# A change to a kernel

A Trainium2 kernel in raw Bass. Each change is traced through the code before it is run; then its result is given, and at the end why.

## The inputs

From the reference program:

~~~python
kernel_name = 'mk_perceiver_d1_seqx_r8_b7f3fa'
~~~

The reference program's inputs, by name, type and shape:

~~~text
x: float32 [16, 64, 128]
ctx_1024: float32 [16, 1601, 128]
L0_xattn_Wq: float32 [128, 128]
L0_xattn_bq: float32 [128]
L0_xattn_Wk: float32 [128, 128]
L0_xattn_bk: float32 [128]
L0_xattn_Wv: float32 [128, 128]
L0_xattn_bv: float32 [128]
L0_xattn_Wo: float32 [128, 128]
L0_xattn_bo: float32 [128]
L0_attn_ln1_w: float32 [128]
L0_attn_ln1_b: float32 [128]
L0_attn_ln2_w: float32 [128]
L0_attn_ln2_b: float32 [128]
L0_attn_in_proj_w: float32 [644, 128]
L0_attn_conv_w: float32 [384, 4]
L0_attn_conv_b: float32 [384]
L0_attn_dt_bias: float32 [4]
L0_attn_A_log: float32 [4]
L0_attn_D_param: float32 [4]
L0_attn_norm_w: float32 [256]
L0_attn_out_proj_w: float32 [128, 256]
L0_attn_fc_w: float32 [512, 128]
L0_attn_fc_b: float32 [512]
L0_attn_proj_w: float32 [128, 512]
L0_attn_proj_b: float32 [128]
L0_ffn_centroid: float32 [8, 128]
L0_ffn_Wg: float32 [8, 128, 342]
L0_ffn_bg: float32 [8, 342]
L0_ffn_W1: float32 [8, 128, 342]
L0_ffn_b1: float32 [8, 342]
L0_ffn_W2: float32 [8, 342, 128]
L0_ffn_b2: float32 [8, 128]
~~~

## The kernel

This version passes the check below. Parts that the changes do not touch are left out, as marked.

~~~python
from contextlib import ExitStack
import concourse.bass as bass
from concourse import mybir
ALU = mybir.AluOpType
ACT = mybir.ActivationFunctionType
AX = mybir.AxisListType
F32 = mybir.dt.float32
BF16 = mybir.dt.bfloat16
P = 128
B, LQ, LK = 16, 64, 1601
H, HD = 16, 8
T = B * LQ
NT = T // P
EPS = 1e-5
G = 4
GH = H // G
TERM = 3 * GH * HD
NK = (LK + P - 1) // P
CH = 401
LKP = NK * P
LKS = 1632
VW, VH = GH * HD + 2, GH - 1
NPROB, NSCORE, NSLOT = 4, 3, 3
PREFETCH = 3
V_BK, V_BQ, V_LN1W, V_LN1B, V_LN2W, V_LN2B = 0, 1, 5, 6, 7, 8
V_CW, V_CB, V_D, V_NW, V_FCB = 9, 21, 24, 26, 28
NV = 32
R_BV, R_BO, R_PB, R_ALOG, R_DTB = 0, 128, 256, 384, 388
NR = 392
MH = 4
E, NH, HT = 8, 3, 114
DT_LAST = 15
def keys_of(k):
    return min(P, LK - k * P)
def ring_order():
    order = [("x", 0, 0), ("q", 0, 0), ("q", 1, 0), ("k", 0, 0), ("k", 0, 1), ("q", 2, 0), ("q", 3, 0)]
    for i in range(-2, B):
        if i + 2 < B:
            order += [("v", i + 2, half) for half in range(2)]
        if 0 <= i + 1 < B:
            order += [("m", i + 1, u) for u in range(16)] + [("t", i + 1, 0)]
        if i + PREFETCH < B:
            order += [("k", i + PREFETCH, half) for half in range(2)]
    return order
RING = {what: n for n, what in enumerate(ring_order())}
BY_ACT = ("x", "k")
# ... lines 47 to 50 left out
EMPTIED = {what: emptied(what) for what in ring_order()}
HOLDERS = ring_order()
def attention(nc, A, keep):
    with ExitStack() as ctx:
        def sb(name, shape, dt=F32):
            return ctx.enter_context(nc.sbuf_tensor(name, shape, dt))
        def pb(name, shape, dt=F32):
            return ctx.enter_context(nc.psum_tensor(name, shape, dt))
        def sem(name):
            return ctx.enter_context(nc.semaphore(name))
        wq = sb("wq", [P, G, P])
# ... lines 62 to 66 left out
        bq_lo = sb("bq_lo", [P, G])
# ... lines 68 to 74 left out
        q_terms = sb("q_terms", [P, G, T], BF16)
# ... lines 76 to 79 left out
        k_hi = sb("k_hi", [P, LKS], BF16)
        k_lo = sb("k_lo", [P, LKS], BF16)
        k_stack = sb("k_stack", [P, NSLOT, G, LKS], BF16)
        q_cur = sb("q_cur", [P, NSLOT, G, GH, LQ], BF16)
        values = sb("values", [P, NSLOT, NK, G * VW])
        probs = sb("probs", [P, NPROB, H * LQ])
        half_max = sb("half_max", [P, 8, 2])
        row_max = sb("row_max", [P, 16])
        shift_hi = sb("shift_hi", [16, P], BF16)
        shift = sb("shift", [16, P], BF16)
        wide = pb("wide", [P, 2, 1024])
        score = pb("score", [P, NSCORE, 512])
        sums = pb("sums", [P, 512])
        s_x = sem("s_x")
        s_const = sem("s_const")
        s_wkv = sem("s_wkv")
        s_later = sem("s_later")
        s_ctx = [sem(f"s_ctx{i}") for i in range(2)]
        s_one = sem("s_one")
        s_wsplit = sem("s_wsplit")
        s_memset = sem("s_memset")
        s_init = sem("s_init")
        s_stat = sem("s_stat")
        s_sqrt = sem("s_sqrt")
# ... lines 104 to 107 left out
        s_qhigh = sem("s_qhigh")
# ... lines 109 to 111 left out
        s_wide = sem("s_wide")
        s_by_act = sem("s_by_act")
        s_by_dve = sem("s_by_dve")
# ... lines 115 to 118 left out
        s_qcur = sem("s_qcur")
        s_rowmax = sem("s_rowmax")
        s_neg = sem("s_neg")
        s_shift = sem("s_shift")
        s_shin = sem("s_shin")
        s_score = sem("s_score")
        s_exp = sem("s_exp")
        s_pv = sem("s_pv")
        s_sums = sem("s_sums")
        N_STACK = 3 * 16
        block = ctx.enter_context(nc.Block())
        def half_free(e, what):
            n = RING[what]
            if n >= 2:
                by_act, count = EMPTIED[HOLDERS[n - 2]]
                e.wait_ge(s_by_act if by_act else s_by_dve, count)
            return n % 2
        def filled(e, what):
            e.wait_ge(s_wide, RING[what] + 1)
            return RING[what] % 2
        def stacks_of(b):
            return s_stack[b % NSLOT], N_STACK * (b // NSLOT + 1)
        @block.sync
        def _(sp):
            sp.dma_start(keep.x[:], A["x"].rearrange("(t p) d -> p t d", p=P)).then_inc(s_x, 16)
            sp.dma_start(wkv[:], A["wkv"]).then_inc(s_wkv, 16)
            for b in range(2):
                sp.dma_start(ctx_in[:, b, :], A["ctx"][:, b, :]).then_inc(s_ctx[b], 16)
            for to, of in ((keep.iota, A["iota"]), (keep.wo, A["wo"]), (keep.win, A["win"]), (keep.wout, A["wout"]),
                           (keep.wfc, A["wfc"]), (keep.wproj, A["wproj"])):
                sp.dma_start(to[:], of).then_inc(s_later, 16)
            sp.dma_start(keep.rows[:], A["rows"].to_broadcast([P, NR])).then_inc(s_later, 16)
            def load(b):
                sp.wait_ge(s_split, b - 1)
                sp.dma_start(ctx_in[:, b % 2, :], A["ctx"][:, b, :]).then_inc(s_ctx[b % 2], 16)
            def stack(b):
                n, done = b % NSLOT, s_stack[b % NSLOT]
                if b >= NSLOT:
                    sp.wait_ge(s_score, 2 * NK * (b - NSLOT + 1))
                else:
                    sp.wait_ge(s_memset, b + 1)
                if b == 0:
                    sp.wait_ge(s_khi0, 2)
                else:
                    sp.wait_ge(s_khi, b)
                for t in range(2):
                    sp.dma_start(k_stack[32 * t:32 * t + 32, n, :, :], k_hi[:, :]).then_inc(done, 16)
                sp.wait_ge(s_klo, b + 1)
                sp.dma_start(k_stack[64:96, n, :, :], k_lo[:, :]).then_inc(done, 16)
            def put_shift(b):
                sp.wait_ge(s_qcur, GH * (b + 1))
                sp.wait_ge(s_shift, b + 1)
                sp.dma_start(q_cur[TERM:TERM + 2, b % NSLOT].rearrange("p g h q -> p (g h q)"),
                             shift[:, :]).then_inc(s_shin, 16)
            for i in range(-3, B):
                if i + 5 < B:
                    load(i + 5)
                if 0 <= i + 2 < B:
                    stack(i + 2)
                if 0 <= i + 1 < B:
                    put_shift(i + 1)
            sp.wait_ge(s_later, 7 * 16)
        @block.gpsimd
        def _(pool):
            def clear_stack(n):
                pool.memset(k_stack[:, n, :, :], 1.0).then_inc(s_memset, 1)
            pool.memset(one[:], 1.0).then_inc(s_one, 1)
            pool.wait_ge(s_one, 1)
            clear_stack(0)
            pool.wait_ge(s_wkv, 16)
            pool.tensor_tensor(wkv_hi[:], wkv[:], one[:].unsqueeze(2).to_broadcast([P, 2, P]),
                               ALU.mult).then_inc(s_wsplit, 1)
            pool.wait_ge(s_wsplit, 1)
            pool.tensor_tensor(wkv_lo[:], wkv[:], wkv_hi[:], ALU.subtract).then_inc(s_wsplit, 1)
            def split(b):
                n = b % 2
                pool.wait_ge(s_ctx[n], 16 * (b // 2 + 1))
                if b >= 2:
                    pool.wait_ge(s_wide, 1 + max(RING["v", b - 2, 1], RING["k", b - 2, 1]))
                if b:
                    pool.tensor_tensor(ctx_hi[:, n, 0:LK], ctx_in[:, n, :], one[:].to_broadcast([P, LK]),
                                       ALU.mult).then_inc(s_splithi, 1)
                    pool.wait_ge(s_splithi, b)
                else:
                    pool.wait_ge(s_first, 1)
                pool.tensor_tensor(ctx_lo[:, n, 0:LK], ctx_in[:, n, :], ctx_hi[:, n, 0:LK],
                                   ALU.subtract).then_inc(s_split, 1)
            def split_keys(b):
                pool.wait_ge(s_by_act, EMPTIED["k", b, 1][1])
                if b:
                    pool.wait_ge(*stacks_of(b - 1))
                    pool.tensor_tensor(k_hi[:, 0:LK], k_full[:, 0:LK], one[:].to_broadcast([P, LK]),
                                       ALU.mult).then_inc(s_khi, 1)
                    pool.wait_ge(s_khi, b)
                else:
                    pool.wait_ge(s_khi0, 2)
                pool.tensor_tensor(k_lo[:, 0:LK], k_full[:, 0:LK], k_hi[:, 0:LK], ALU.subtract).then_inc(s_klo, 1)
            def lay_queries(b):
                if b >= NSLOT:
                    pool.wait_ge(s_score, 2 * NK * (b - NSLOT + 1))
                if b == 0:
                    pool.wait_ge(s_by_dve, EMPTIED["q", G - 1, 0][1])
                for r in range(GH):
                    pool.tensor_scalar(q_cur[:, b % NSLOT, :, r, :], q_terms[:, :, LQ * b:LQ * b + LQ],
                                       keep.marks[:, r:r + 1], None, ALU.mult).then_inc(s_qcur, 1)
            split(0)
            clear_stack(1)
            split(1)
            for i in range(-2, B):
                if i == -2:
                    split_keys(0)
                    clear_stack(2)
                if i + 2 < B:
                    lay_queries(i + 2)
                if 1 <= i + 2 < B:
                    split_keys(i + 2)
                if i + 4 < B:
                    split(i + 4)
        @block.tensor
        def _(pe):
            def product3(out, lhs_hi, lhs_lo, rhs_hi, rhs_lo):
                pe.matmul(out, lhs_hi, rhs_hi, start=True, stop=False)
                pe.matmul(out, lhs_hi, rhs_lo, start=False, stop=False)
                return pe.matmul(out, lhs_lo, rhs_hi, start=False, stop=True)
            def queries(g):
                w = half_free(pe, ("q", g, 0))
                for h in range(2):
                    pe.wait_ge(s_xtc, h + 1)
                    last = pe.matmul(wide[:, w, 512 * h:512 * h + 512], wq[:, g, :], xnT[:, 512 * h:512 * h + 512],
                                     start=True, stop=True)
                last.then_inc(s_wide, 1)
            def keys(b, half):
                n, w = b % 2, half_free(pe, ("k", b, half))
                if half == 0:
                    pe.wait_ge(s_split, b + 1)
                for c in range(2):
                    at = CH * (2 * half + c)
                    last = product3(wide[:, w, 512 * c:512 * c + CH], wkv_hi[:, 0, :], wkv_lo[:, 0, :],
                                    ctx_hi[:, n, at:at + CH], ctx_lo[:, n, at:at + CH])
                last.then_inc(s_wide, 1)
            def vals(b, half):
                n, w = b % 2, half_free(pe, ("v", b, half))
                for k in range(7 * half, 7 + 6 * half):
                    at = P * (k - 7 * half)
                    ks = slice(k * P, k * P + P)
                    last = product3(wide[:, w, at:at + P], ctx_hi[:, n, ks], ctx_lo[:, n, ks],
                                    wkv_hi[:, 1, :], wkv_lo[:, 1, :])
                last.then_inc(s_wide, 1)
            def maxima(b, u):
                g, pair, part = u // 4, u // 2 % 2, u % 2
                n, w = b % NSLOT, half_free(pe, ("m", b, u))
                if u == 0:
                    pe.wait_ge(*stacks_of(b))
                    pe.wait_ge(s_qcur, GH * (b + 1))
                for c in range(2):
                    at = min(CH * (2 * part + c), LK - CH)
                    last = pe.matmul(wide[:, w, 512 * c:512 * c + CH],
                                     q_cur[0:TERM, n, g, 2 * pair:2 * pair + 2].rearrange("p h q -> p (h q)"),
                                     k_stack[0:TERM, n, g, at:at + CH], start=True, stop=True)
                last.then_inc(s_wide, 1)
            def turn_max(b):
                w = half_free(pe, ("t", b, 0))
                pe.wait_ge(s_rowmax, b + 1)
                pe.matmul(wide[0:16, w, 0:P], row_max[:, :], nident[:], start=True, stop=True).then_inc(s_wide, 1)
            def scores(b, k):
                n, m = b % NSLOT, keys_of(k)
                if k == 0:
                    pe.wait_ge(s_shin, 16 * (b + 1))
                for u in range(2):
                    unit = 2 * (NK * b + k) + u
                    if unit >= NSCORE:
                        pe.wait_ge(s_exp, unit - NSCORE + 1)
                    for g in (2 * u, 2 * u + 1):
                        last = pe.matmul(score[0:m, unit % NSCORE, 256 * (g % 2):256 * (g % 2) + 256],
                                         k_stack[:, n, g, k * P:k * P + m],
                                         q_cur[:, n, g].rearrange("p h q -> p (h q)"), start=True, stop=True)
                    last.then_inc(s_score, 1)
            def sum_values(b, k):
                n, m, slot = b % NSLOT, keys_of(k), (NK * b + k) % NPROB
                if k == 0:
                    pe.wait_ge(s_by_dve, EMPTIED["v", b, 1][1])
                    if b:
                        pe.wait_ge(s_sums, b)
                pe.wait_ge(s_exp, 2 * (NK * b + k) + 2)
                for c, (first, heads) in enumerate(((0, VH), (VH, 1))):
                    for g in range(G):
                        q = (GH * g + first) * LQ
                        last = pe.matmul(sums[32 * g:32 * g + 32, first * LQ:(first + heads) * LQ],
                                         values[0:m, n, k, VW * g + 2 * c:VW * g + 2 * c + 32],
                                         probs[0:m, slot, q:q + heads * LQ],
                                         start=(k == 0 and c == 0), stop=(k == NK - 1), skip_group_check=True)
                last.then_inc(s_pv, 1)
            pe.wait_ge(s_const, 16 * 5)
            for t in range(NT):
# ... lines 313 to 318 left out
            pe.wait_ge(s_wsplit, 2)
            pe.wait_ge(s_init, 3)
            keys(0, 0)
            keys(0, 1)
            queries(2)
            queries(3)
            pe.wait_ge(s_by_dve, EMPTIED["q", G - 1, 0][1])
            for i in range(-2, B):
                work, more = i >= 0, 0 <= i + 1 < B
                for k in range(NK):
                    if k == 0 and i + 2 < B:
                        vals(i + 2, 0)
                        vals(i + 2, 1)
                    if work:
                        scores(i, k)
                    if more and k < 11:
                        maxima(i + 1, k + (k + 1) // 2)
                    if work and k:
                        sum_values(i, k - 1)
                    if more and k < 10 and k % 2 == 0:
                        maxima(i + 1, k + k // 2 + 1)
                    if more and k == 11:
                        turn_max(i + 1)
                    if k >= 11 and i + PREFETCH < B:
                        keys(i + PREFETCH, k - 11)
                if work:
                    sum_values(i, NK - 1)
        @block.scalar
        def _(act):
            for to, of in ((keep.ident, A["ident"]), (keep.marks, A["marks"]), (keep.vecs, A["vecs"]), (wq, A["wq"]),
                           (nident, A["nident"])):
                act.dma_start(to[:], of).then_inc(s_const, 16)
            act.wait_ge(s_stat, 2 * NT + 2)
            nc.scalar.activation(rstd[:], rstd[:], ACT.Sqrt).then_inc(s_sqrt, 1)
            act.wait_ge(s_ctx[0], 16)
            nc.scalar.copy(ctx_hi[:, 0, 0:LK], ctx_in[:, 0, :]).then_inc(s_first, 1)
            act.wait_ge(s_xt, 1)
            nc.scalar.copy(xnT[:, 0:512], wide[:, 0, 0:512]).then_inc(s_xtc, 1)
            filled(act, ("x", 0, 0))
            nc.scalar.copy(xnT[:, 512:1024], wide[:, 0, 512:1024]).then_inc(s_xtc, 1)
            act.wait_ge(s_const, 16 * 5)
            act.wait_ge(s_bq, 1)
            act.wait_ge(s_xtc, 2)
            act.sem_inc(s_by_act, 1)
            def query_high(g):
                w = filled(act, ("q", g, 0))
                if g >= 2:
                    act.wait_ge(s_by_dve, EMPTIED["q", g - 2, 0][1])
                nc.scalar.activation(q_high[:, g % 2, :].rearrange("p (h c) -> p h c", h=2),
                                     wide[:, w, :].rearrange("p (h c) -> p h c", h=2), ACT.Identity,
                                     bias=bq_lo[:, g:g + 1], scale=keep.marks[:, GH:GH + 1]).then_inc(s_qhigh, 1)
            def keys_out(b, half):
                w = filled(act, ("k", b, half))
                src = wide[:, w, :].rearrange("p (c k) -> p c k", c=2)[:, :, 0:CH]
                if b == 0:
                    nc.scalar.activation(k_hi[:, 2 * CH * half:2 * CH * half + 2 * CH].rearrange(
                        "p (c k) -> p c k", c=2), src, ACT.Identity,
                        bias=keep.vecs[:, V_BK:V_BK + 1]).then_inc(s_khi0, 1)
                elif half == 0:
                    act.wait_ge(s_klo, b)
                nc.scalar.activation(k_full[:, 2 * CH * half:2 * CH * half + 2 * CH].rearrange(
                    "p (c k) -> p c k", c=2), src, ACT.Identity,
                    bias=keep.vecs[:, V_BK:V_BK + 1]).then_inc(s_by_act, 1)
            query_high(0)
            query_high(1)
            act.wait_ge(s_init, 5)
            keys_out(0, 0)
            keys_out(0, 1)
            query_high(2)
            query_high(3)
            nc.scalar.activation(bq_exp[:], bq_lo[:], ACT.Exp)
            for i in range(-2, B):
                for k in range(NK):
                    m, step = keys_of(k), NK * i + k
                    if i >= 0:
                        for u in range(2):
                            act.wait_ge(s_score, 2 * step + u + 1)
                            if u == 0 and step >= NPROB:
                                act.wait_ge(s_pv, step - NPROB + 1)
                            nc.scalar.activation(probs[0:m, step % NPROB, 512 * u:512 * u + 512],
                                                 score[0:m, (2 * step + u) % NSCORE, :], ACT.Exp,
                                                 scale=HD ** -0.5).then_inc(s_exp, 1)
                    if k >= 11 and i + PREFETCH < B:
                        keys_out(i + PREFETCH, k - 11)
        @block.vector
        def _(dve):
            dve.memset(values[:].rearrange("p n k (g c) -> p (n k g) c", c=VW)[:, :, 0:VW:VW - 1],
                       1.0).then_inc(s_init, 1)
            for buf in (ctx_hi, ctx_lo):
                dve.memset(buf[:, :, LK:LKP], 0.0).then_inc(s_init, 1)
            for buf in (k_hi, k_lo):
                dve.memset(buf[:, LK:LKS], 0.0).then_inc(s_init, 1)
            dve.wait_ge(s_x, 16)
            for t in range(NT):
                dve.bn_stats(stats[:, t, :], keep.x[:, t, :]).then_inc(s_stat, 1)
            for t in range(NT):
                dve.wait_ge(s_stat, t + 1)
                dve.bn_aggr(mean_var[:, t, :], stats[:, t, :]).then_inc(s_stat, 1)
            dve.wait_ge(s_stat, 2 * NT)
            dve.tensor_scalar(rstd[:], mean_var[:, :, 1], EPS, None, ALU.add).then_inc(s_stat, 1)
            dve.wait_ge(s_stat, 2 * NT + 1)
            dve.reciprocal(rstd[:], rstd[:]).then_inc(s_stat, 1)
            dve.wait_ge(s_const, 16 * 5)
            dve.tensor_scalar(bq_lo[:], keep.vecs[:, V_BQ:V_BQ + G], keep.marks[:, GH:GH + 1], None,
                              ALU.mult).then_inc(s_bq, 1)
            dve.wait_ge(s_sqrt, 1)
            for t in range(NT):
                dve.tensor_scalar(xn[:, t, :], keep.x[:, t, :], mean_var[:, t, 0:1], rstd[:, t:t + 1],
                                  ALU.subtract, ALU.mult).then_inc(s_xn, 1)
            for g in range(G):
                w = filled(dve, ("q", g, 0))
                dve.wait_ge(s_qhigh, g + 1)
                dve.scalar_tensor_tensor(out=q_terms[:, g, :], in0=wide[:, w, :],
                                         scalar=keep.vecs[:, V_BQ + g:V_BQ + g + 1], in1=q_high[:, g % 2, :],
                                         op0=ALU.add, op1=ALU.subtract).then_inc(s_by_dve, 1)
            def vals_out(b, half):
                w, nk = filled(dve, ("v", b, half)), 7 - half
                if half == 0 and b >= NSLOT:
                    dve.wait_ge(s_pv, NK * (b - NSLOT + 1))
                src = wide[:, w, 0:P * nk].rearrange("p (k g c) -> p k g c", k=nk, g=G)
                dst = values[:, b % NSLOT, 7 * half:7 * half + nk, :].rearrange("p k (g c) -> p k g c", g=G)
                dve.tensor_copy(dst[:, :, :, 1:VW - 1], src).then_inc(s_by_dve, 1)
            def maximum(b, u):
                w = filled(dve, ("m", b, u))
                dve.tensor_reduce(half_max[:, u // 2, u % 2:u % 2 + 1],
                                  wide[:, w, :].rearrange("p (c k) -> p c k", c=2)[:, :, 0:CH],
                                  AX.XY, ALU.max).then_inc(s_by_dve, 1)
            def shifts(b):
                dve.wait_ge(s_by_dve, EMPTIED["m", b, 15][1])
                dve.tensor_reduce(row_max[:].rearrange("p (a h) -> p a h", a=2),
                                  half_max[:].unsqueeze(1).to_broadcast([P, 2, H // 2, 2]),
                                  AX.X, ALU.max).then_inc(s_rowmax, 1)
                w = filled(dve, ("t", b, 0))
                if b:
                    dve.wait_ge(s_shin, 16 * b)
                dve.tensor_copy(shift_hi[:, :], wide[0:16, w, 0:P]).then_inc(s_neg, 1)
                dve.wait_ge(s_neg, b + 1)
                dve.scalar_tensor_tensor(out=shift[:, :], in0=shift_hi[:, :],
                                         scalar=keep.marks[0:16, GH + 1:GH + 2], in1=wide[0:16, w, 0:P],
                                         op0=ALU.mult, op1=ALU.add).then_inc(s_shift, 1)
                dve.wait_ge(s_shift, b + 1)
                dve.sem_inc(s_by_dve, 1)
            dve.wait_ge(s_init, 5)
            for i in range(-2, B):
                if i + 2 < B:
                    vals_out(i + 2, 0)
                    vals_out(i + 2, 1)
                if 0 <= i + 1 < B:
                    for u in range(16):
                        maximum(i + 1, u)
                    shifts(i + 1)
                if i >= 0:
                    dve.wait_ge(s_pv, NK * (i + 1))
                    dve.tensor_copy(keep.sums[:, :, i * LQ:i * LQ + LQ],
                                    sums[:, 0:GH * LQ].rearrange("p (j q) -> p j q", j=GH)).then_inc(s_sums, 1)
            dve.wait_ge(s_by_dve, EMPTIED["t", B - 1, 0][1])
def mamba_mlp(nc, A, keep):
    with ExitStack() as ctx:
        def sb(name, shape, dt=F32):
            return ctx.enter_context(nc.sbuf_tensor(name, shape, dt))
        def pb(name, shape, dt=F32):
            return ctx.enter_context(nc.psum_tensor(name, shape, dt))
        def sem(name):
            return ctx.enter_context(nc.semaphore(name))
        rows, vecs, ident = keep.rows, keep.vecs, keep.ident
# ... lines 484 to 536 left out
        def tok(t):
            return slice(t * P, t * P + P)
# ... lines 539 to 542 left out
        MM_BANK = ((2, 3, 4), (5, 0, 1))
        Z_BANK = ((4, 7), (6, 5))
        FC_BANK = ((2, 3, 4, 6), (7, 0, 1, 5))
        TURN_BANK = (4, 6)
        EARLY = 5
        BC_SLOT, CB_SLOT, YA_SLOT = (1, 0, 1, 0), 2, (0, 1)
        @block.sync
        def _(sp):
            sp.dma_start(sel_in[:], A["sel"]).then_inc(s["sel"], 16)
            for e in range(E):
                if e >= 2:
                    sp.wait_ge(s["wsp"], 2 * e - 2)
                sp.dma_start(w_stage[:, e % 2], A["wgu"][:, e]).then_inc(s_stage[e % 2], 16)
            sp.dma_start(keep.w2[:], A["w2"]).then_inc(s["w"], 16)
            sp.dma_start(keep.bgu[:], A["bgu"]).then_inc(s["w"], 16)
            sp.dma_start(keep.b2[:], A["b2"]).then_inc(s["w"], 16)
            sp.dma_start(keep.cent[:], A["cent"]).then_inc(s["w"], 16)
            sp.wait_ge(s["w"], 64)
        @block.gpsimd
        def _(pool):
            pool.tensor_tensor(x_bias[:], keep.x[:], rows[:, R_BO:R_BO + P].unsqueeze(1).to_broadcast(
                [P, NT, P]), ALU.add).then_inc(s["xb"], 1)
            pool.tensor_copy(delta[:], ident[:].unsqueeze(1).to_broadcast([P, 8, P])).then_inc(s["init"], 1)
            for c in range(2):
                pool.tensor_scalar(wout_n[:, c, :], keep.wout[:, c, :], vecs[:, V_NW + c:V_NW + c + 1], None,
# ... lines 568 to 573 left out
            def split(e):
                pool.wait_ge(s_stage[e % 2], 16 * (e // 2 + 1))
                src = w_stage[:, e % 2].rearrange("p g c -> p (g c)")
                hi = keep.w_hi[:, e].rearrange("p g c -> p (g c)")
                lo = keep.w_lo[:, e].rearrange("p g c -> p (g c)")
                pool.tensor_tensor(hi, src, one[:].to_broadcast([P, 2 * NH * HT]), ALU.mult).then_inc(s["wsp"], 1)
                pool.wait_ge(s["wsp"], 2 * e + 1)
                pool.tensor_tensor(lo, src, hi, ALU.subtract).then_inc(s["wsp"], 1)
# ... lines 582 to 1034 left out
def experts(nc, A, keep, out):
    with ExitStack() as ctx:
        def sb(name, shape, dt=F32):
            return ctx.enter_context(nc.sbuf_tensor(name, shape, dt))
        def pb(name, shape, dt=F32):
            return ctx.enter_context(nc.psum_tensor(name, shape, dt))
        def sem(name):
            return ctx.enter_context(nc.semaphore(name))
# ... lines 1043 to 1091 left out
        def _(sp):
            rows_out = out.rearrange("(t p) d -> p t d", p=P)
            for h in range(2):
                sp.wait_ge(s["acc"], 2 * E + 1 + h)
                sp.dma_start(rows_out[:, 4 * h:4 * h + 4, :], acc[:, 4 * h:4 * h + 4, :]).then_inc(s["w"], 16)
            sp.wait_ge(s["w"], 2 * 16)
# ... lines 1098 to 1145 left out
        def _(act):
            def route(step):
                if step == 0:
                    act.wait_ge(s["top"], NT + 1)
                    nc.scalar.activation(far[:], far[:], ACT.Sqrt).then_inc(s["te"], 1)
                if step == 1:
                    act.wait_ge(s["rt"], 5)
                    nc.scalar.activation(gap[:], gap[:], ACT.Tanh, scale=0.5).then_inc(s["te"], 1)
                if step == 3:
                    act.wait_ge(s["weT"], 1)
                    for h in range(2):
                        nc.scalar.copy(weT[:, 4 * h:4 * h + 4, :].rearrange("p t c -> p (t c)"),
                                       small[0:E, h, :]).then_inc(s["wtc"], 1)
            def gates(e, h, par, between):
                if h == 0:
                    nc.scalar.copy(gate_bias[:, par, :], bgu[:, bass.ds(e, 1), 0, :].rearrange(
                        "p e c -> p (e c)")).then_inc(s["gb"], 1)
                    act.wait_ge(s["gb"], e + 1)
                for n in range(NH):
                    w = (3 * h + n) % 2
                    act.wait_ge(s["gu"], e * 6 + (3 * h + n + 1))
                    act.wait_ge(s["hid"], e * 6 + (3 * h + n + 1))
                    nc.scalar.activation(gate[:, w, :], gu[0:HT, w, 0, :], ACT.Silu,
                                         bias=gate_bias[:, par, n:n + 1]).then_inc(s["gate"], 1)
            per_expert(act, gates, lambda e, h, part: None, route)
        @block.vector
        def _(dve):
# ... lines 1173 to 1175 left out
            dve.tensor_copy(t_hi[:, second], tT[:, second]).then_inc(s["sp"], 1)
            dve.wait_ge(s["sp"], 1)
            dve.tensor_tensor(t_lo[:, second], tT[:, second], t_hi[:, second], ALU.subtract).then_inc(s["sp"], 1)
# ... lines 1179 to 1183 left out
            def per_expert_of(ap):
                return ap.to_broadcast([P, NT, E])
            def route(part):
                if part == 0:
                    for h in range(2):
# ... lines 1189 to 1197 left out
                    for t in range(NT):
                        dve.max(top[:, t, :], dist2[:, t, :]).then_inc(s["top"], 1)
                    dve.wait_ge(s["top"], NT)
                    dve.tensor_copy(far[:], top[:, :, 0:2]).then_inc(s["top"], 1)
# ... lines 1202 to 1224 left out
                dve.wait_ge(s["sel"], 1)
            def weigh(e, h, part):
                if part == 0:
                    return
# ... lines 1229 to 1248 left out
def program(nc, A, out):
    with ExitStack() as ctx:
        def sb(name, shape, dt=F32):
            return ctx.enter_context(nc.sbuf_tensor("keep_" + name, shape, dt))
        keep = Keep()
        keep.x = sb("x", [P, NT, P])
        keep.ident = sb("ident", [P, P])
        keep.marks = sb("marks", [P, GH + 2])
        keep.vecs = sb("vecs", [P, NV])
        keep.rows = sb("rows", [P, NR])
        keep.iota = sb("iota", [P, E])
        keep.sums = sb("sums", [P, GH, T])
        keep.wo = sb("wo", [P, P])
        keep.win = sb("win", [P, 644])
        keep.wout = sb("wout", [P, 2, P])
        keep.wfc = sb("wfc", [P, 4 * P])
        keep.wproj = sb("wproj", [P, 4, P])
        attention(nc, A, keep)
        keep.tT = sb("tT", [P, T])
        keep.w_hi = sb("w_hi", [P, E, 2, NH * HT], BF16)
        keep.w_lo = sb("w_lo", [P, E, 2, NH * HT], BF16)
        keep.bgu = sb("bgu", [HT, E, 2, NH])
        keep.b2 = sb("b2", [E, P])
        keep.cent = sb("cent", [P, E])
        keep.cent_sq = sb("cent_sq", [P, E])
        keep.ones = sb("ones", [P, P])
        keep.norms = sb("norms", [P, NT])
        keep.dots = sb("dots", [P, 5 * E])
        keep.t_hi = sb("t_hi", [P, T], BF16)
        keep.t_lo = sb("t_lo", [P, T], BF16)
        keep.w2 = sb("w2", [HT, E, NH, P])
        mamba_mlp(nc, A, keep)
        experts(nc, A, keep, out)
def lay_out(a):
    import numpy as np
    f = np.float32
    g = {k.replace("L0_", ""): np.asarray(v) for k, v in a.items()}
    wq = np.zeros((P, G, 4, GH, HD), f)
    bq = np.zeros((4, GH, HD, G), f)
    wq[:, :, :3] = g["xattn_Wq"].T.reshape(P, G, 1, GH, HD)
    bq[:3] = g["xattn_bq"].reshape(G, GH, HD).transpose(1, 2, 0)
    marks = np.zeros((4, GH, HD, GH + 2), f)
    for h in range(GH):
        marks[:3, h, :, h] = 1
    marks[1, :, :, GH] = 1
    marks = marks.reshape(P, GH + 2)
    marks[H // 2:H, GH + 1] = -1
    wk = g["xattn_Wk"].T.reshape(P, G, GH, HD).transpose(0, 2, 3, 1)
    bk = g["xattn_bk"].reshape(G, GH, HD).transpose(1, 2, 0)
    def cols(v):
        return v.reshape(-1, P).T
    conv = g["attn_conv_w"].reshape(3, P, 4).transpose(1, 0, 2).reshape(P, 12)
    vecs = np.concatenate([
        cols(bk.reshape(-1)), bq.reshape(P, G), cols(g["attn_ln1_w"]), cols(g["attn_ln1_b"]),
        cols(g["attn_ln2_w"]), cols(g["attn_ln2_b"]), conv, cols(g["attn_conv_b"]),
        cols(np.repeat(g["attn_D_param"], 64)), cols(g["attn_norm_w"]), cols(g["attn_fc_b"])], 1)
# ... lines 1305 to 1307 left out
    return {
# ... lines 1309 to 1314 left out
        "iota": np.tile(np.arange(E, dtype=f), (P, 1)),
        "sel": c(np.broadcast_to(np.tile(np.eye(MH, dtype=f), (3, 1))[:, :, None], (3 * MH, MH, P))),
# ... lines 1317 to 1330 left out
def kernel(**inputs):
# ... lines 1332 to 1336 left out
    aps = {k: nc.dram_tensor(f"in_{k}", v.shape, F32, kind="ExternalInput").ap()
           for k, v in arrays.items()}
    out = nc.dram_tensor("out_0", (T, P), F32, kind="ExternalOutput").ap()
# ... lines 1340 to 1343 left out
~~~

## The check

Each version is built for the chip and then run in the instruction-level simulator with its race detector on. The run must end, and the outputs must be finite and agree with the reference within bounds. A version can fail by a data race, a semaphore race, a deadlock, NaN or inf, wrong values, a read of memory that it has not written, or a refusal by the build. The simulator fills memory that was never written with NaN and refuses most reads of bytes that still belong to an earlier tile.

## Change 1, to the kernel above

~~~diff
--- before.py
+++ after.py
@@ -14,14 +14,19 @@
 EPS = 1e-5
 G = 4
 GH = H // G
-TERM = 3 * GH * HD
+PAIR = 2 * HD
+TERM = 3 * PAIR
+HALVES = (0, 64)
 NK = (LK + P - 1) // P
 CH = 401
 LKP = NK * P
 LKS = 1632
 VW, VH = GH * HD + 2, GH - 1
-NPROB, NSCORE, NSLOT = 4, 3, 3
+NPROB, NSCORE, NSLOT, NQ = 4, 3, 3, 4
 PREFETCH = 3
+LEAD = 4
+M_LOW, M_SIGN = 2, 3
+V_STEPS, K_STEPS, T_STEP = (3, 5), (7, 8), 9
 V_BK, V_BQ, V_LN1W, V_LN1B, V_LN2W, V_LN2B = 0, 1, 5, 6, 7, 8
 V_CW, V_CB, V_D, V_NW, V_FCB = 9, 21, 24, 26, 28
 NV = 32
@@ -32,15 +37,20 @@
 DT_LAST = 15
 def keys_of(k):
     return min(P, LK - k * P)
+def units_at(i, k):
+    return [(b, u) for b in (i + 1, i + 2) if 0 <= b < B for u in range(16)
+            if NK * (b - 1) - LEAD + NK * u // 16 == NK * i + k]
 def ring_order():
     order = [("x", 0, 0), ("q", 0, 0), ("q", 1, 0), ("k", 0, 0), ("k", 0, 1), ("q", 2, 0), ("q", 3, 0)]
     for i in range(-2, B):
-        if i + 2 < B:
-            order += [("v", i + 2, half) for half in range(2)]
-        if 0 <= i + 1 < B:
-            order += [("m", i + 1, u) for u in range(16)] + [("t", i + 1, 0)]
-        if i + PREFETCH < B:
-            order += [("k", i + PREFETCH, half) for half in range(2)]
+        for k in range(NK):
+            order += [("m",) + unit for unit in units_at(i, k)]
+            if k in V_STEPS and i + 2 < B:
+                order += [("v", i + 2, V_STEPS.index(k))]
+            if k == T_STEP and 0 <= i + 1 < B:
+                order += [("t", i + 1, 0)]
+            if k in K_STEPS and i + PREFETCH < B:
+                order += [("k", i + PREFETCH, K_STEPS.index(k))]
     return order
 RING = {what: n for n, what in enumerate(ring_order())}
 BY_ACT = ("x", "k")
@@ -80,11 +90,12 @@
         k_hi = sb("k_hi", [P, LKS], BF16)
         k_lo = sb("k_lo", [P, LKS], BF16)
         k_stack = sb("k_stack", [P, NSLOT, G, LKS], BF16)
-        q_cur = sb("q_cur", [P, NSLOT, G, GH, LQ], BF16)
+        q_cur = sb("q_cur", [P, NQ, G, 2, LQ], BF16)
         values = sb("values", [P, NSLOT, NK, G * VW])
         probs = sb("probs", [P, NPROB, H * LQ])
-        half_max = sb("half_max", [P, 8, 2])
+        half_max = sb("half_max", [P, 2, G, 4])
         row_max = sb("row_max", [P, 16])
+        ones_in = sb("ones_in", [2 * NSLOT * G, LKS], BF16)
         shift_hi = sb("shift_hi", [16, P], BF16)
         shift = sb("shift", [16, P], BF16)
         wide = pb("wide", [P, 2, 1024])
@@ -95,9 +106,9 @@
         s_wkv = sem("s_wkv")
         s_later = sem("s_later")
         s_ctx = [sem(f"s_ctx{i}") for i in range(2)]
+        s_ones = sem("s_ones")
         s_one = sem("s_one")
         s_wsplit = sem("s_wsplit")
-        s_memset = sem("s_memset")
         s_init = sem("s_init")
         s_stat = sem("s_stat")
         s_sqrt = sem("s_sqrt")
@@ -125,7 +136,7 @@
         s_exp = sem("s_exp")
         s_pv = sem("s_pv")
         s_sums = sem("s_sums")
-        N_STACK = 3 * 16
+        N_STACK = 6 * 16
         block = ctx.enter_context(nc.Block())
         def half_free(e, what):
             n = RING[what]
@@ -148,6 +159,9 @@
                            (keep.wfc, A["wfc"]), (keep.wproj, A["wproj"])):
                 sp.dma_start(to[:], of).then_inc(s_later, 16)
             sp.dma_start(keep.rows[:], A["rows"].to_broadcast([P, NR])).then_inc(s_later, 16)
+            sp.wait_ge(s_init, 6)
+            for half in HALVES:
+                sp.dma_start(k_stack[half + TERM:half + TERM + 2, :, :, :], ones_in[:, :]).then_inc(s_ones, 16)
             def load(b):
                 sp.wait_ge(s_split, b - 1)
                 sp.dma_start(ctx_in[:, b % 2, :], A["ctx"][:, b, :]).then_inc(s_ctx[b % 2], 16)
@@ -155,36 +169,36 @@
                 n, done = b % NSLOT, s_stack[b % NSLOT]
                 if b >= NSLOT:
                     sp.wait_ge(s_score, 2 * NK * (b - NSLOT + 1))
-                else:
-                    sp.wait_ge(s_memset, b + 1)
                 if b == 0:
                     sp.wait_ge(s_khi0, 2)
                 else:
                     sp.wait_ge(s_khi, b)
                 for t in range(2):
-                    sp.dma_start(k_stack[32 * t:32 * t + 32, n, :, :], k_hi[:, :]).then_inc(done, 16)
+                    for half in HALVES:
+                        at = half + PAIR * t
+                        sp.dma_start(k_stack[at:at + PAIR, n, :, :], k_hi[half:half + 64, :]).then_inc(done, 16)
                 sp.wait_ge(s_klo, b + 1)
-                sp.dma_start(k_stack[64:96, n, :, :], k_lo[:, :]).then_inc(done, 16)
+                for half in HALVES:
+                    at = half + PAIR * 2
+                    sp.dma_start(k_stack[at:at + PAIR, n, :, :], k_lo[half:half + 64, :]).then_inc(done, 16)
             def put_shift(b):
-                sp.wait_ge(s_qcur, GH * (b + 1))
+                sp.wait_ge(s_qcur, 2 * (b + 1))
                 sp.wait_ge(s_shift, b + 1)
-                sp.dma_start(q_cur[TERM:TERM + 2, b % NSLOT].rearrange("p g h q -> p (g h q)"),
-                             shift[:, :]).then_inc(s_shin, 16)
+                for p, half in enumerate(HALVES):
+                    sp.dma_start(q_cur[half + TERM:half + TERM + 2, b % NQ].rearrange("p g h q -> p (g h q)"),
+                                 shift[8 * p:8 * p + 8, :]).then_inc(s_shin, 16)
             for i in range(-3, B):
+                if 0 <= i + 2 < B:
+                    stack(i + 2)
                 if i + 5 < B:
                     load(i + 5)
-                if 0 <= i + 2 < B:
-                    stack(i + 2)
                 if 0 <= i + 1 < B:
                     put_shift(i + 1)
             sp.wait_ge(s_later, 7 * 16)
         @block.gpsimd
         def _(pool):
-            def clear_stack(n):
-                pool.memset(k_stack[:, n, :, :], 1.0).then_inc(s_memset, 1)
             pool.memset(one[:], 1.0).then_inc(s_one, 1)
             pool.wait_ge(s_one, 1)
-            clear_stack(0)
             pool.wait_ge(s_wkv, 16)
             pool.tensor_tensor(wkv_hi[:], wkv[:], one[:].unsqueeze(2).to_broadcast([P, 2, P]),
                                ALU.mult).then_inc(s_wsplit, 1)
@@ -214,26 +228,21 @@
                     pool.wait_ge(s_khi0, 2)
                 pool.tensor_tensor(k_lo[:, 0:LK], k_full[:, 0:LK], k_hi[:, 0:LK], ALU.subtract).then_inc(s_klo, 1)
             def lay_queries(b):
-                if b >= NSLOT:
-                    pool.wait_ge(s_score, 2 * NK * (b - NSLOT + 1))
+                if b >= NQ:
+                    pool.wait_ge(s_score, 2 * NK * (b - NQ + 1))
                 if b == 0:
                     pool.wait_ge(s_by_dve, EMPTIED["q", G - 1, 0][1])
-                for r in range(GH):
-                    pool.tensor_scalar(q_cur[:, b % NSLOT, :, r, :], q_terms[:, :, LQ * b:LQ * b + LQ],
+                for r in range(2):
+                    pool.tensor_scalar(q_cur[:, b % NQ, :, r, :], q_terms[:, :, LQ * b:LQ * b + LQ],
                                        keep.marks[:, r:r + 1], None, ALU.mult).then_inc(s_qcur, 1)
             split(0)
-            clear_stack(1)
             split(1)
-            for i in range(-2, B):
-                if i == -2:
-                    split_keys(0)
-                    clear_stack(2)
-                if i + 2 < B:
-                    lay_queries(i + 2)
-                if 1 <= i + 2 < B:
-                    split_keys(i + 2)
-                if i + 4 < B:
+            for i in range(-3, B):
+                if 2 <= i + 4 < B:
                     split(i + 4)
+                if i + PREFETCH < B:
+                    split_keys(i + PREFETCH)
+                    lay_queries(i + PREFETCH)
         @block.tensor
         def _(pe):
             def product3(out, lhs_hi, lhs_lo, rhs_hi, rhs_lo):
@@ -265,34 +274,37 @@
                                     wkv_hi[:, 1, :], wkv_lo[:, 1, :])
                 last.then_inc(s_wide, 1)
             def maxima(b, u):
-                g, pair, part = u // 4, u // 2 % 2, u % 2
+                g, part = u // 4, u % 4
                 n, w = b % NSLOT, half_free(pe, ("m", b, u))
                 if u == 0:
                     pe.wait_ge(*stacks_of(b))
-                    pe.wait_ge(s_qcur, GH * (b + 1))
-                for c in range(2):
-                    at = min(CH * (2 * part + c), LK - CH)
-                    last = pe.matmul(wide[:, w, 512 * c:512 * c + CH],
-                                     q_cur[0:TERM, n, g, 2 * pair:2 * pair + 2].rearrange("p h q -> p (h q)"),
-                                     k_stack[0:TERM, n, g, at:at + CH], start=True, stop=True)
+                    pe.wait_ge(s_qcur, 2 * (b + 1))
+                at = min(CH * part, LK - CH)
+                for p, half in enumerate(HALVES):
+                    last = pe.matmul(wide[:, w, 512 * p:512 * p + CH],
+                                     q_cur[half:half + TERM, b % NQ, g].rearrange("p h q -> p (h q)"),
+                                     k_stack[half:half + TERM, n, g, at:at + CH], start=True, stop=True)
                 last.then_inc(s_wide, 1)
             def turn_max(b):
                 w = half_free(pe, ("t", b, 0))
-                pe.wait_ge(s_rowmax, b + 1)
+                pe.wait_ge(s_rowmax, 2 * (b + 1))
                 pe.matmul(wide[0:16, w, 0:P], row_max[:, :], nident[:], start=True, stop=True).then_inc(s_wide, 1)
             def scores(b, k):
-                n, m = b % NSLOT, keys_of(k)
+                n, m, step = b % NSLOT, keys_of(k), NK * b + k
                 if k == 0:
-                    pe.wait_ge(s_shin, 16 * (b + 1))
-                for u in range(2):
-                    unit = 2 * (NK * b + k) + u
-                    if unit >= NSCORE:
-                        pe.wait_ge(s_exp, unit - NSCORE + 1)
-                    for g in (2 * u, 2 * u + 1):
-                        last = pe.matmul(score[0:m, unit % NSCORE, 256 * (g % 2):256 * (g % 2) + 256],
-                                         k_stack[:, n, g, k * P:k * P + m],
-                                         q_cur[:, n, g].rearrange("p h q -> p (h q)"), start=True, stop=True)
-                    last.then_inc(s_score, 1)
+                    pe.wait_ge(s_shin, 32 * (b + 1))
+                    if b == 0:
+                        pe.wait_ge(s_ones, 32)
+                if 2 * step >= NSCORE:
+                    pe.wait_ge(s_exp, 2 * step + 1 - NSCORE + 1)
+                for g in range(G):
+                    for p, half in enumerate(HALVES):
+                        last = pe.matmul(score[0:m, (2 * step + p) % NSCORE, P * g:P * g + P],
+                                         k_stack[half:half + TERM + 2, n, g, k * P:k * P + m],
+                                         q_cur[half:half + TERM + 2, b % NQ, g].rearrange("p h q -> p (h q)"),
+                                         start=True, stop=True)
+                        if g == G - 1:
+                            last.then_inc(s_score, 1)
             def sum_values(b, k):
                 n, m, slot = b % NSLOT, keys_of(k), (NK * b + k) % NPROB
                 if k == 0:
@@ -324,25 +336,26 @@
             queries(3)
             pe.wait_ge(s_by_dve, EMPTIED["q", G - 1, 0][1])
             for i in range(-2, B):
-                work, more = i >= 0, 0 <= i + 1 < B
                 for k in range(NK):
-                    if k == 0 and i + 2 < B:
-                        vals(i + 2, 0)
-                        vals(i + 2, 1)
-                    if work:
+                    if i >= 0:
                         scores(i, k)
-                    if more and k < 11:
-                        maxima(i + 1, k + (k + 1) // 2)
-                    if work and k:
+                    units = units_at(i, k)
+                    if units:
+                        maxima(*units[0])
+                    if i >= 0 and k >= 2 and k % 2 == 0:
+                        sum_values(i, k - 2)
                         sum_values(i, k - 1)
-                    if more and k < 10 and k % 2 == 0:
-                        maxima(i + 1, k + k // 2 + 1)
-                    if more and k == 11:
+                    if i >= 1 and k == 0:
+                        sum_values(i - 1, NK - 1)
+                    for unit in units[1:]:
+                        maxima(*unit)
+                    if k in V_STEPS and i + 2 < B:
+                        vals(i + 2, V_STEPS.index(k))
+                    if k == T_STEP and 0 <= i + 1 < B:
                         turn_max(i + 1)
-                    if k >= 11 and i + PREFETCH < B:
-                        keys(i + PREFETCH, k - 11)
-                if work:
-                    sum_values(i, NK - 1)
+                    if k in K_STEPS and i + PREFETCH < B:
+                        keys(i + PREFETCH, K_STEPS.index(k))
+            sum_values(B - 1, NK - 1)
         @block.scalar
         def _(act):
             for to, of in ((keep.ident, A["ident"]), (keep.marks, A["marks"]), (keep.vecs, A["vecs"]), (wq, A["wq"]),
@@ -366,7 +379,7 @@
                     act.wait_ge(s_by_dve, EMPTIED["q", g - 2, 0][1])
                 nc.scalar.activation(q_high[:, g % 2, :].rearrange("p (h c) -> p h c", h=2),
                                      wide[:, w, :].rearrange("p (h c) -> p h c", h=2), ACT.Identity,
-                                     bias=bq_lo[:, g:g + 1], scale=keep.marks[:, GH:GH + 1]).then_inc(s_qhigh, 1)
+                                     bias=bq_lo[:, g:g + 1], scale=keep.marks[:, M_LOW:M_LOW + 1]).then_inc(s_qhigh, 1)
             def keys_out(b, half):
                 w = filled(act, ("k", b, half))
                 src = wide[:, w, :].rearrange("p (c k) -> p c k", c=2)[:, :, 0:CH]
@@ -391,15 +404,16 @@
                 for k in range(NK):
                     m, step = keys_of(k), NK * i + k
                     if i >= 0:
-                        for u in range(2):
-                            act.wait_ge(s_score, 2 * step + u + 1)
-                            if u == 0 and step >= NPROB:
+                        for p in range(2):
+                            act.wait_ge(s_score, 2 * step + p + 1)
+                            if p == 0 and step >= NPROB:
                                 act.wait_ge(s_pv, step - NPROB + 1)
-                            nc.scalar.activation(probs[0:m, step % NPROB, 512 * u:512 * u + 512],
-                                                 score[0:m, (2 * step + u) % NSCORE, :], ACT.Exp,
-                                                 scale=HD ** -0.5).then_inc(s_exp, 1)
-                    if k >= 11 and i + PREFETCH < B:
-                        keys_out(i + PREFETCH, k - 11)
+                            nc.scalar.activation(
+                                probs[0:m, step % NPROB, :].rearrange("r (g p c) -> r p g c", g=G, p=2)[:, p],
+                                score[0:m, (2 * step + p) % NSCORE, :].rearrange("r (g c) -> r g c", g=G), ACT.Exp,
+                                scale=HD ** -0.5).then_inc(s_exp, 1)
+                    if k in K_STEPS and i + PREFETCH < B:
+                        keys_out(i + PREFETCH, K_STEPS.index(k))
         @block.vector
         def _(dve):
             dve.memset(values[:].rearrange("p n k (g c) -> p (n k g) c", c=VW)[:, :, 0:VW:VW - 1],
@@ -408,6 +422,7 @@
                 dve.memset(buf[:, :, LK:LKP], 0.0).then_inc(s_init, 1)
             for buf in (k_hi, k_lo):
                 dve.memset(buf[:, LK:LKS], 0.0).then_inc(s_init, 1)
+            dve.memset(ones_in[:], 1.0).then_inc(s_init, 1)
             dve.wait_ge(s_x, 16)
             for t in range(NT):
                 dve.bn_stats(stats[:, t, :], keep.x[:, t, :]).then_inc(s_stat, 1)
@@ -419,7 +434,7 @@
             dve.wait_ge(s_stat, 2 * NT + 1)
             dve.reciprocal(rstd[:], rstd[:]).then_inc(s_stat, 1)
             dve.wait_ge(s_const, 16 * 5)
-            dve.tensor_scalar(bq_lo[:], keep.vecs[:, V_BQ:V_BQ + G], keep.marks[:, GH:GH + 1], None,
+            dve.tensor_scalar(bq_lo[:], keep.vecs[:, V_BQ:V_BQ + G], keep.marks[:, M_LOW:M_LOW + 1], None,
                               ALU.mult).then_inc(s_bq, 1)
             dve.wait_ge(s_sqrt, 1)
             for t in range(NT):
@@ -440,37 +455,41 @@
                 dve.tensor_copy(dst[:, :, :, 1:VW - 1], src).then_inc(s_by_dve, 1)
             def maximum(b, u):
                 w = filled(dve, ("m", b, u))
-                dve.tensor_reduce(half_max[:, u // 2, u % 2:u % 2 + 1],
+                dve.tensor_reduce(half_max[:, :, u // 4, u % 4],
                                   wide[:, w, :].rearrange("p (c k) -> p c k", c=2)[:, :, 0:CH],
-                                  AX.XY, ALU.max).then_inc(s_by_dve, 1)
+                                  AX.X, ALU.max).then_inc(s_by_dve, 1)
             def shifts(b):
                 dve.wait_ge(s_by_dve, EMPTIED["m", b, 15][1])
-                dve.tensor_reduce(row_max[:].rearrange("p (a h) -> p a h", a=2),
-                                  half_max[:].unsqueeze(1).to_broadcast([P, 2, H // 2, 2]),
-                                  AX.X, ALU.max).then_inc(s_rowmax, 1)
+                for p in range(2):
+                    dve.tensor_reduce(row_max[:, 8 * p:8 * p + 8].rearrange("p (a g) -> p a g", a=2),
+                                      half_max[:, p].unsqueeze(1).to_broadcast([P, 2, G, 4]),
+                                      AX.X, ALU.max).then_inc(s_rowmax, 1)
                 w = filled(dve, ("t", b, 0))
                 if b:
-                    dve.wait_ge(s_shin, 16 * b)
+                    dve.wait_ge(s_shin, 32 * b)
                 dve.tensor_copy(shift_hi[:, :], wide[0:16, w, 0:P]).then_inc(s_neg, 1)
                 dve.wait_ge(s_neg, b + 1)
                 dve.scalar_tensor_tensor(out=shift[:, :], in0=shift_hi[:, :],
-                                         scalar=keep.marks[0:16, GH + 1:GH + 2], in1=wide[0:16, w, 0:P],
+                                         scalar=keep.marks[0:16, M_SIGN:M_SIGN + 1], in1=wide[0:16, w, 0:P],
                                          op0=ALU.mult, op1=ALU.add).then_inc(s_shift, 1)
                 dve.wait_ge(s_shift, b + 1)
                 dve.sem_inc(s_by_dve, 1)
-            dve.wait_ge(s_init, 5)
+            dve.wait_ge(s_init, 6)
+            def sums_out(b):
+                dve.wait_ge(s_pv, NK * (b + 1))
+                dve.tensor_copy(keep.sums[:, :, b * LQ:b * LQ + LQ],
+                                sums[:, 0:GH * LQ].rearrange("p (j q) -> p j q", j=GH)).then_inc(s_sums, 1)
             for i in range(-2, B):
-                if i + 2 < B:
-                    vals_out(i + 2, 0)
-                    vals_out(i + 2, 1)
-                if 0 <= i + 1 < B:
-                    for u in range(16):
-                        maximum(i + 1, u)
-                    shifts(i + 1)
-                if i >= 0:
-                    dve.wait_ge(s_pv, NK * (i + 1))
-                    dve.tensor_copy(keep.sums[:, :, i * LQ:i * LQ + LQ],
-                                    sums[:, 0:GH * LQ].rearrange("p (j q) -> p j q", j=GH)).then_inc(s_sums, 1)
+                for k in range(NK):
+                    for unit in units_at(i, k):
+                        maximum(*unit)
+                    if k == 1 and i >= 1:
+                        sums_out(i - 1)
+                    if k in V_STEPS and i + 2 < B:
+                        vals_out(i + 2, V_STEPS.index(k))
+                    if k == T_STEP and 0 <= i + 1 < B:
+                        shifts(i + 1)
+            sums_out(B - 1)
             dve.wait_ge(s_by_dve, EMPTIED["t", B - 1, 0][1])
 def mamba_mlp(nc, A, keep):
     with ExitStack() as ctx:
@@ -1253,7 +1272,7 @@
         keep = Keep()
         keep.x = sb("x", [P, NT, P])
         keep.ident = sb("ident", [P, P])
-        keep.marks = sb("marks", [P, GH + 2])
+        keep.marks = sb("marks", [P, 4])
         keep.vecs = sb("vecs", [P, NV])
         keep.rows = sb("rows", [P, NR])
         keep.iota = sb("iota", [P, E])
@@ -1283,18 +1302,18 @@
     import numpy as np
     f = np.float32
     g = {k.replace("L0_", ""): np.asarray(v) for k, v in a.items()}
-    wq = np.zeros((P, G, 4, GH, HD), f)
-    bq = np.zeros((4, GH, HD, G), f)
-    wq[:, :, :3] = g["xattn_Wq"].T.reshape(P, G, 1, GH, HD)
-    bq[:3] = g["xattn_bq"].reshape(G, GH, HD).transpose(1, 2, 0)
-    marks = np.zeros((4, GH, HD, GH + 2), f)
-    for h in range(GH):
-        marks[:3, h, :, h] = 1
-    marks[1, :, :, GH] = 1
-    marks = marks.reshape(P, GH + 2)
-    marks[H // 2:H, GH + 1] = -1
-    wk = g["xattn_Wk"].T.reshape(P, G, GH, HD).transpose(0, 2, 3, 1)
-    bk = g["xattn_bk"].reshape(G, GH, HD).transpose(1, 2, 0)
+    wq = np.zeros((P, G, 2, 4, 2, HD), f)
+    bq = np.zeros((2, 4, 2, HD, G), f)
+    wq[:, :, :, :3] = g["xattn_Wq"].T.reshape(P, G, 2, 1, 2, HD)
+    bq[:, :3] = g["xattn_bq"].reshape(G, 2, 1, 2, HD).transpose(1, 2, 3, 4, 0)
+    marks = np.zeros((2, 4, 2, HD, 4), f)
+    for h in range(2):
+        marks[:, :3, h, :, h] = 1
+    marks[:, 1, :, :, M_LOW] = 1
+    marks = marks.reshape(P, 4)
+    marks[4:8, M_SIGN] = marks[12:16, M_SIGN] = -1
+    wk = g["xattn_Wk"].T.reshape(P, G, 2, 2, HD).transpose(0, 2, 3, 4, 1)
+    bk = g["xattn_bk"].reshape(G, 2, 2, HD).transpose(1, 2, 3, 0)
     def cols(v):
         return v.reshape(-1, P).T
     conv = g["attn_conv_w"].reshape(3, P, 4).transpose(1, 0, 2).reshape(P, 12)
~~~

### Trace

1. The diff in order.
 - Constants: `PAIR` = 16, `TERM` = 48, `HALVES` = (0, 64), `NQ` = 4, `LEAD` = 4, `V_STEPS` (3, 5), `K_STEPS` (7, 8), `T_STEP` 9.
 - `units_at` and `ring_order`: the order of holders of the two `wide` slots.
 - Buffers: `q_cur` [P, 4, G, 2, LQ], `half_max` [P, 2, G, 4], new `ones_in` [24, 1632]; `s_ones` in, `s_memset` out; `N_STACK` 96.
 - SP: ones DMAs, six stack DMAs, `stack` ahead of `load`, two `put_shift` DMAs.
 - Pool: `clear_stack` gone; `split`, `split_keys`, `lay_queries` reordered.
 - PE: `maxima`, `turn_max`, `scores` rewritten; `sum_values` delayed.
 - ACT: `probs` view, mark column, key steps.
 - DVE: `ones_in` memset, `maximum`, `shifts`, `sums_out`, loop by step.
 - Host: `marks` of 4 columns; `wq`, `bq`, `wk`, `bk` permuted.

2. Shapes of the DMAs. A stack DMA writes 16 partitions × 4 × 1632 from 64 × 1632, equal counts. The host order of `wk` makes the K partition 64·half + 4·(8h + d) + g, so 64 source rows fall on 16 destination rows with g in the free dimension. The ones DMA writes 2 × 3·4·1632 from 24 × 1632. `put_shift` writes 2 × 512 from 8 × 128. All agree.

3. Who writes each row that `scores` reads? It reads rows half to half + 50. Rows 0–47 of each half come from the six DMAs, covered by `stacks_of(b)` ≥ 96 per use. Rows 48–49 come from the ones DMAs, and `pe.wait_ge(s_ones, 32)` covers them at batch 0. SP issues them after `sp.wait_ge(s_init, 6)`, and the DVE's sixth initial memset is `ones_in`. In `q_cur`, rows 48–49 come from `put_shift`, after `s_qcur` ≥ 2(b + 1), and PE waits `s_shin` ≥ 32(b + 1). The removed memsets leave no row that is read unwritten.

4. Slot reuse. `lay_queries(4)` waits `s_score` ≥ 26, which is batch 0 complete, with slot 0 of four. `stack(3)` waits the same count for slot 0 of three. Both are consistent with NK = 13.

5. Ring order. At k = 9 of trip i, `units_at` returns batch i + 2 with 13u//16 = 0, so u = 0 and 1. Unit 15 of batch i + 1 falls at -4 + 12, which is k = 8. At k = 8 the ring holds m(i+1, 15), k(i+3, 1); at k = 9 it holds m(i+2, 0), m(i+2, 1), t(i+1). PE and DVE follow that order. The body of `emptied` is left out, so its counts are read through their use only.

6. Is there a cycle of waits? At i = 0, k = 9, PE waits for stack(2). SP issues it in its trip 0 after put_shift(0), which needs t(0) from trip -1. It needs `s_khi` ≥ 2, from keys(2) at trip -1, k = 7, 8. Pool's split(3) ahead of that needs v(1, 1) at trip -1, k = 5, and load(3). At i = 1, stack(3) needs scores of batch 0, finished in trip 0. `sum_values(i-1, 12)` at k = 0 precedes `sums_out(i-1)` at k = 1, and `sum_values(i, 0)` at k = 2 then finds `s_sums` ≥ i. The `s_pv` wait of ACT asks for step - 3 sums, and PE is at most about three steps behind. No cycle appears.

7. `maximum` and `shifts`. `half_max` has no batch index. `maximum(b, u)` writes `half_max[:, :, u // 4, u % 4]`. In DVE trip i = -1, k = 9, the loop first issues `maximum(1, 0)` and `maximum(1, 1)`, writing [.., 0, 0] and [.., 0, 1], and then `shifts(0)`, whose reduction reads all of `half_max[:, p]`. Does `dve.wait_ge(s_by_dve, EMPTIED["m", b, 15][1])` cover those two writes? It names m(0, 15), which is before m(1, 0) and m(1, 1) on the DVE.

8. Is something else placed between? `maximum(1, 1)` waits only for `s_wide`; PE's write of m(1, 1) waits for the holder two places before it, k(2, 1), not m(1, 0). The `filled` wait on t(0) stands after the two reductions. So the reductions follow two unconfirmed writers of bytes they read. The Trainium skill's page VectorE: DVE Perf Modes states that the drain does not make a same-engine read-after-write safe without a semaphore. This is an unordered read-after-write at shifts(0), repeated through batch 14.

9. What would the values be? Group 0 of batch 0 would take two of its four partial maxima from batch 1. The shift is common to all keys of a query and the ones columns of `values` carry the denominator, so moderate errors in the shift may cancel. The unordered access itself does not go away.

10. `scores`, first trips. The old code waited per unit, `if unit >= NSCORE`. The new one has `if 2 * step >= NSCORE: pe.wait_ge(s_exp, 2 * step + 1 - NSCORE + 1)`.
 - Step 0: units 0 and 1, banks 0 and 1, no wait.
 - Step 1: units 2 and 3, banks 2 and 0. The test is 2 ≥ 3, false, so no wait.
 - Step 2: units 4 and 5, banks 1 and 2, wait `s_exp` ≥ 3, correct.
 Unit 3 therefore writes bank 0 while nothing requires ACT's Exp of unit 0 to have read it; `s_exp` ≥ 1 was needed.

11. Does another wait order step 1 after that Exp? Between scores(0, 0) and scores(0, 1), PE issues only maxima of batch 1 at k = 0. Their waits go to holders emptied by the DVE, and the DVE waits for `s_wide`. `sum_values`, which waits on `s_exp`, begins at k = 2. So nothing orders them. The matmul write and the ACT read share a bank and its quadrants, and the skill's page PSUM — Partial Sum Buffer says such a coincidence raises `PSUM_COLLISION` and is not arbitrated.

12. Remaining places. From step 2 on, unit 2·step + 1 reuses the bank of unit 2·step - 2, covered by 2·step - 1 exps. The row tiles at 0 and 64 write separate banks within a step, and `maxima` puts p in separate 512-column banks. The `probs` view sends column 128c of half p to g·256 + p·128, which is the head order that `sum_values` reads. `marks` columns 2 and 3 are used consistently; rows 4–7 and 12–15 carry the sign, matching the two copies per half in `row_max`.

13. Weighing. Two unordered pairs are certain on every schedule of waits: `half_max` at shifts(0), met first in trip -1, and score bank 0 at step 1 in trip 0. Nothing illegal at build and no cycle was found. Wrong values are the lesser possibility. The forecast is a data race reported by the race detector.

Verdict before the run: it fails with a data race (chance of passing: 4 in 100).

### Result

The version failed with a data race.

~~~text
RaceCondition: Single-core race (core 0)
READ(half_max) without proper synchronization with prior op WRITE(half_max) which is DVE instruction #58, but this READ is only synchronized with DVE instructions through #57.
Prior Instruction I-7333 : DVE TensorReduce wait:S[s_wide]>=32 out=[dt.float32@half_max_set:[[32, 128], [16, 2]]] in=[dt.float32@wide_set+1024:[[2048, 128], [512, 2], [1, 401]]] op=AluOpType.max axis=AxisListType.X  update:S[s_by_dve]++1
Current Instruction I-7337 : DVE TensorReduce wait:S[s_by_dve]>=24 out=[dt.float32@row_max_set:[[16, 128], [1, 8]]] in=[dt.float32@half_max_set:[[32, 128], [0, 2], [4, 4], [1, 4]]] op=AluOpType.max axis=AxisListType.X  update:S[s_rowmax]++1
~~~

## Trying a fix

Step 7 names this pair; step 10 a second. I-7333, `s_wide` >= 32, is `maximum(1, 0)`; I-7337, `s_by_dve` >= 24, is `shifts(0)`. A wait alone would leave batch 1's maxima in batch 0's entries, so `half_max` needs a batch index; step 1 needs its `s_exp` wait.

~~~diff
--- before.py
+++ after.py
@@ -94,5 +94,5 @@
         values = sb("values", [P, NSLOT, NK, G * VW])
         probs = sb("probs", [P, NPROB, H * LQ])
-        half_max = sb("half_max", [P, 2, G, 4])
+        half_max = sb("half_max", [P, 2, 2, G, 4])
         row_max = sb("row_max", [P, 16])
         ones_in = sb("ones_in", [2 * NSLOT * G, LKS], BF16)
@@ -296,5 +296,5 @@
                     if b == 0:
                         pe.wait_ge(s_ones, 32)
-                if 2 * step >= NSCORE:
+                if 2 * step + 1 >= NSCORE:
                     pe.wait_ge(s_exp, 2 * step + 1 - NSCORE + 1)
                 for g in range(G):
@@ -456,5 +456,5 @@
             def maximum(b, u):
                 w = filled(dve, ("m", b, u))
-                dve.tensor_reduce(half_max[:, :, u // 4, u % 4],
+                dve.tensor_reduce(half_max[:, b % 2, :, u // 4, u % 4],
                                   wide[:, w, :].rearrange("p (c k) -> p c k", c=2)[:, :, 0:CH],
                                   AX.X, ALU.max).then_inc(s_by_dve, 1)
@@ -463,5 +463,5 @@
                 for p in range(2):
                     dve.tensor_reduce(row_max[:, 8 * p:8 * p + 8].rearrange("p (a g) -> p a g", a=2),
-                                      half_max[:, p].unsqueeze(1).to_broadcast([P, 2, G, 4]),
+                                      half_max[:, b % 2, p].unsqueeze(1).to_broadcast([P, 2, G, 4]),
                                       AX.X, ALU.max).then_inc(s_rowmax, 1)
                 w = filled(dve, ("t", b, 0))
~~~

`shifts(b)` now reads only entries whose last writer, m(b, 15), its wait covers. Batch b + 2 reuses them after the `filled` wait on t(b), which PE signals only after both reductions. At step 1 the wait becomes `s_exp` >= 1, the Exp of unit 0, which ACT can reach. The buffer adds 128 bytes per partition, a small space risk. The larger risk is a fault hidden behind the first, in left-out lines or in the reordered loops. Chance of passing: 84 in 100.

The patched version passed the check.

The run confirms that the four hunks together pass the check; the patched version was not run on a chip. It cures the `half_max` fault by giving adjacent batches separate entries, at 128 bytes per partition, and keeps the early maxima. The `2 * step + 1` hunk was not tested alone: the code supports it, but no run proves it. It adds a wait at step 1 only. No other printed place shows either slip.

## Why change 1 failed

A reduction may read a buffer only if a wait or an explicit drain ahead of it covers the last write to those bytes, and if no later batch has written there. Before the change, the vector loop ran all 16 `maximum(i + 1, u)` and `shifts(i + 1)` before the next batch's maxima, so one copy was enough.

A chip is exposed too. The Trainium skill's VectorE page says the drain does not make a same-engine read-after-write safe, though one intervening op removed the staleness it measured, so the stale read concerns `maximum(1, 1)`, directly before the first reduction; and a landed write already spoils `row_max`. How far outputs would move is not run; a common shift may largely cancel.

The trace in hindsight. The forecast was right, and steps 7 and 8 decided it. In step 12, `column 128c` should read column 128g. Step 5 could read the counts of the left-out `emptied` through their use only; the count in the message agrees with the ring as printed. The second fault, steps 10 and 11, holds by the code, but no run shows it, because the check stopped earlier. The patched version does not have it: at step 1 the test 3 >= 3 holds and PE waits for one Exp.

To carry over. When a reordering lets the next batch's producers run before the current batch's reduction, check that every buffer between them either has a copy for each batch in flight or is not written again until the reduction has read it, and which producer the reduction's wait count really ends at.
